# A change to a kernel

A Trainium2 kernel in raw Bass. Each change is traced through the code before it is run; then its result is given, and at the end why.

## The inputs

From the reference program:

~~~python
kernel_name = 'mk_adj_preln_d2_adj_r2_4b2689'
~~~

The reference program's inputs, by name, type and shape:

~~~text
x: float32 [4096, 128]
adj: float32 [4096, 4096]
L0_gnn_kernel: float32 [128, 128]
L0_gnn_bias: float32 [128]
L0_gnn_beta: float32 [4096]
L1_gnn_W_msg: float32 [128, 128]
L1_gnn_b_msg: float32 [128]
L1_gnn_W_q: float32 [128, 128]
L1_gnn_W_k: float32 [128, 128]
L1_gnn_gate_bias: float32 []
L1_gnn_W_upd: float32 [256, 128]
L1_gnn_b_upd: float32 [128]
L1_gnn_ln_gamma: float32 [128]
L1_gnn_ln_beta: float32 [128]
~~~

## The kernel

This version passes the check below. Parts that the changes do not touch are left out, as marked.

~~~python
import concourse.bass as bass
from concourse import mybir
from contextlib import ExitStack
P = 128
N = 4096
F = 128
CHUNKS = N // P
BLOCKS = 4
W = N // BLOCKS
HALF = 512
# ... lines 11 to 22 stand in the diff
NS, NN = len(SPLIT_IN_GROUP), len(NATIVE_IN_GROUP)
SPLIT0 = [c for c in range(CHUNKS) if c % GROUP in SPLIT_IN_GROUP]
NATIVE0 = [c for c in range(CHUNKS) if c % GROUP in NATIVE_IN_GROUP]
NSPLIT = len(SPLIT0)
POOL0 = [c for c in SPLIT0 if c % GROUP in LO_BY_POOL]
DVE0 = [c for c in SPLIT0 if c % GROUP in LO_BY_DVE]
DVE1 = [c for c in range(CHUNKS) if c % GROUP in HI_BY_DVE]
ACT1 = [c for c in range(CHUNKS) if c not in DVE1]
LN_EPS = 1e-5
F32 = mybir.dt.float32
F32R = mybir.dt.float32r
ALU = mybir.AluOpType
ACT = mybir.ActivationFunctionType
class Slots:
    def __init__(self, start, project, residual, shift, relu, turn, turned, message, msg_copy, msg_lo,
                 msg_turn, m_hi, m_lo):
        self.start, self.project, self.residual, self.shift, self.relu = start, project, residual, shift, relu
        self.turn, self.turned, self.message, self.msg_copy, self.msg_lo = turn, turned, message, msg_copy, msg_lo
        self.msg_turn, self.m_hi, self.m_lo = msg_turn, m_hi, m_lo
IN_LAYER0 = Slots([1, 15], project=0, residual=3, shift=5, relu=5, turn=4, turned=7, message=6, msg_copy=9,
# ... lines 43 to 49 stand in the diff
def gnn_kernel(nc, x, adj_t, weights, rows, cols, out):
    ctx = ExitStack()
    with ctx:
        def sb(name, shape, dt=F32):
            return ctx.enter_context(nc.sbuf_tensor(name, shape, dt))
        def pb(name, shape):
            return ctx.enter_context(nc.psum_tensor(name, shape, F32))
# ... lines 57 to 66 stand in the diff
        hq_lo = sb("hq_lo", [P, HQ], F32R)
        x1 = sb("x1", [P, CHUNKS, F])
        u1 = sb("u1", [P, CHUNKS, F])
        msg_hi = sb("msg_hi", [P, CHUNKS, F], F32R)
# ... lines 71 to 76 stand in the diff
        msgt_f = sb("msgt_f", [P, HALF])
        node_c = sb("node_c", [P, HALF])
        fin_rows = [node_a[:, :, :], msgt_f[:, :].rearrange("p (a f) -> p a f", a=SUBS)]
        fin_out = [node_b[:, :], node_c[:, :]]
        w_sb = sb("w_sb", [P, 6, F])
        W0, WMSG, WU_H, WU_A, WQ_T, WK_T = (w_sb[:, k, :] for k in range(6))
        rows_sb = sb("rows_sb", [P, 4 * F + 1])
        BIAS0, B_UPD, GAMMA, BETA_LN = (rows_sb[:, k * F:(k + 1) * F] for k in range(4))
        GATE_BIAS = rows_sb[:, 4 * F:4 * F + 1]
        cols_sb = sb("cols_sb", [P, CHUNKS + 1])
        B_MSG = cols_sb[:, CHUNKS:CHUNKS + 1]
        g_hi = sb("g_hi", [P, F], F32R)
        g_lo = sb("g_lo", [P, F], F32R)
        ident = sb("ident", [P, P])
        ones = sb("ones", [P, 1])
        minus_half = sb("minus_half", [P, GROUP])
        eps = sb("eps", [P, GROUP])
        stats_sb = sb("stats_sb", [P, 2 * SUBS, 6])
        mean_var_sb = sb("mean_var_sb", [P, 2 * SUBS, 2])
        ve_sb = sb("ve_sb", [P, 3, 2 * SUBS])
        def ln_half(hb):
            rows_h = slice(hb * SUBS, (hb + 1) * SUBS)
# ... lines 99 to 112 stand in the diff
        w_landed = sem("w_landed")
        rows_landed = sem("rows_landed")
        cols_landed = sem("cols_landed")
        adj_landed = [sem(f"adj_landed{r}") for r in range(RING)]
        consts_ready = sem("consts_ready")
        ident_zeroed = sem("ident_zeroed")
        ident_ready = sem("ident_ready")
        bn_done = sem("bn_done")
        stats_ready = sem("stats_ready")
        eps_added = sem("eps_added")
# ... lines 123 to 128 left out
        g_ready = sem("g_ready")
        g_hi_ready = sem("g_hi_ready")
        g_lo_ready = sem("g_lo_ready")
        diag_added = sem("diag_added")
        deg_added = sem("deg_added")
        adj_hi_ready = sem("adj_hi_ready")
        adj_lo_pool = sem("adj_lo_pool")
        adj_lo_dve = sem("adj_lo_dve")
        adj_used = sem("adj_used")
# ... lines 138 to 155 left out
        sig_ready = sem("sig_ready")
        squared = sem("squared")
        gate_ready = sem("gate_ready")
        gate_hi_act = sem("gate_hi_act")
        gate_hi_dve = sem("gate_hi_dve")
        gate_lo_ready = sem("gate_lo_ready")
        gate_used = sem("gate_used")
        updated = sem("updated")
        summed = sem("summed")
        frelu_ready = sem("frelu_ready")
# ... lines 166 to 171 stand in the diff
            return ap[:, e * P:(e + 1) * P]
        def half(ap, k):
            return ap[:, k * HALF:(k + 1) * HALF]
        def h_split(c, part):
            return part[:, SPLIT0.index(c) * F:(SPLIT0.index(c) + 1) * F]
        def half_nodes(ap, b, hb):
            return ap[:, bass.ds(b * (W // P) + hb * SUBS, SUBS), :]
        def half_cols(ap, b, hb):
            return ap[:, bass.ds(b * W + hb * HALF, HALF)]
        def pair_of(c):
            return (c // 2) % RING
# ... lines 183 to 188 stand in the diff
            else:
                eng.wait_ge(adj_lo_dve, b * len(DVE0) + DVE0.index(c) + 1)
        def wait_gate_hi(eng, b, c):
            if c in ACT1:
                eng.wait_ge(gate_hi_act, b * len(ACT1) + ACT1.index(c) + 1)
            else:
                eng.wait_ge(gate_hi_dve, b * len(DVE1) + DVE1.index(c) + 1)
        def prev(b, c, back, first):
            if first and c < back:
                return None
            return b * CHUNKS + (c - back + 1)
# ... lines 200 to 207 stand in the diff
                    if layer == 1:
# ... lines 209 to 219 stand in the diff
                    load(0, b, p)
            for p in range(PAIRS):
                load(1, 0, p, first=True)
            def store(b, hb):
                sp.wait_ge(scaled, 3 * (2 * b + hb + 1))
                dst = out[bass.ds(2 * b + hb, 1)].rearrange("o p n -> (o p) n")
                sp.dma_start(dst, fin_out[hb]).then_inc(out_stored, 16)
            with sp.Fori(1, BLOCKS) as b:
                for p in range(PAIRS):
                    load(1, b, p)
                    for hb in range(2):
                        if p == (FIN_START[hb] + SL_FNORM + 3) // 2 + RING:
                            store(b - 1, hb)
            for hb in range(2):
                store(BLOCKS - 1, hb)
            sp.wait_ge(out_stored, 16 * HALVES)
        @block.tensor
        def _(pe):
            def split_products(dst, w_hi, w_lo, m_hi, m_lo, start, stop, before_lo=None):
                for k, (wt, mv) in enumerate([(w_hi, m_hi), (w_lo, m_hi), (w_hi, m_lo)]):
                    if k == 2 and before_lo is not None:
                        before_lo()
                    for hf in range(2):
                        mm = pe.matmul(half(dst, hf), wt, mv(hf), start=start and k == 0, stop=stop and k == 2)
                return mm
            pe.wait_ge(w_landed, 16)
            pe.matmul(SCR0[:, 0:F], WQ_T, WK_T, start=True, stop=True).then_inc(g_ready, 1)
            def tile0(b, c, first):
                if first and c % GROUP == 0:
                    pe.wait_ge(h_ready, c // GROUP + 1)
# ... lines 250 to 256 stand in the diff
                        mm = pe.matmul(half(agg_ps, hf), h_f32[:, NATIVE0.index(c), :],
                                       half(adj[:, pair_of(c), c % 2, :], hf), start=start, stop=stop)
                else:
                    s = SPLIT0.index(c)
                    if start and not first:
# ... lines 262 to 269 stand in the diff
                for hb in range(2):
                    at, r = slot - sl.start[hb], 2 * b + hb
# ... lines 272 to 278 stand in the diff
                        else:
                            pe.wait_ge(g_lo_ready, 1)
                        if hb == 0:
                            for e in range(W // P):
                                pe.matmul(SCR1[:, e:e + 1], sub(deg_block, e), ones[:, 0:1], start=True, stop=True)
                        for e in range(SUBS):
                            mm = pe.matmul(sub(SCR0, e), sub(agg_sb, hb * SUBS + e), W0, start=True, stop=True)
                        mm.then_inc(projected, 1)
                    if at == sl.turn:
                        pe.wait_ge(h2_ready, r + 1)
                        for e in range(SUBS):
                            mm = pe.transpose(sub(SCR0, e), node_a[:, e, :], ident[:, :])
                        mm.then_inc(h2_turned, 1)
                    if at == sl.message:
                        pe.wait_ge(h2t_ready, r + 1)
                        pe.matmul(SCR1, WMSG, node_b[:, :], start=True, stop=True).then_inc(msgt_ready, 1)
                        for e in range(SUBS):
                            mm = pe.matmul(sub(SCR0, e), sub(node_b, e), WU_H, start=True, stop=True)
                        mm.then_inc(msgt_ready, 1)
                    if at == sl.msg_turn:
                        pe.wait_ge(u1_ready, r + 1)
                        pe.wait_ge(msgt_copied, 2 * (r + 1))
                        for e in range(SUBS):
                            mm = pe.transpose(sub(SCR0, e), sub(msgt_f, e), ident[:, :])
                        mm.then_inc(msg_turned, 1)
            def query(b_next):
                for k, (wt, mv) in enumerate([(g_hi, msgt_hi), (g_lo, msgt_hi), (g_hi, msgt_lo)]):
                    for hf in range(2):
                        mm = pe.matmul(half(scr, hf), wt[:, :], half_cols(mv, b_next, hf), start=k == 0, stop=k == 2)
                mm.then_inc(q_ready, 1)
            def logits(b, c, first):
                if c == 0:
                    pe.wait_ge(q_lo_ready, b + 1)
                if first and c in (0, 24, 28):
                    pe.wait_ge(msgt_split, HALVES if c == 28 else HALVES - 1 if c == 24 else HALVES - 2)
                free = prev(b, c, 2, first)
                if free is not None:
                    pe.wait_ge(sig_ready, free)
                par = b % 2
                split_products(logit_ps[:, c % 2, :], sub(msgt_hi, c), sub(msgt_lo, c),
                               lambda hf: half_cols(hq_hi, par, hf),
                               lambda hf: half_cols(hq_lo, par, hf), True, True).then_inc(logit_ready, 1)
            def aggregate(b, c, first):
                t = b * CHUNKS + c
                if c == 0:
                    pe.wait_ge(sum_copied, 2 * (BLOCKS + b))
                if first and c in (0, 24, 28):
# ... lines 326 to 333 stand in the diff
                    at, r = slot - start[hb], 2 * b + hb
                    if at == SL_UPDATE:
                        pe.wait_ge(sum_copied, 2 * (BLOCKS + b + 1))
                        pe.wait_ge(q_lo_ready, b + 2)
                        for e in range(SUBS):
                            mm = pe.matmul(sub(half(scr, hb), e), sub(agg_sb, hb * SUBS + e), WU_A, start=True, stop=True)
                        mm.then_inc(updated, 1)
            for c in range(CHUNKS):
                tile0(0, c, True)
            pe.wait_ge(ident_ready, 1)
            with pe.Fori(1, BLOCKS) as b:
# ... lines 345 to 349 left out
            for c in range(CHUNKS):
                logits(0, c, True)
                if c >= LAG:
                    aggregate(0, c - LAG, True)
                epilogue0(BLOCKS - 1, c, IN_LAYER1)
# ... lines 355 to 357 left out
            with pe.Fori(1, BLOCKS) as b:
                for c in range(CHUNKS):
                    logits(b, c, False)
                    if c >= LAG:
                        aggregate(b, c - LAG, False)
                    else:
                        aggregate(b - 1, CHUNKS - LAG + c, False)
                    epilogue1(b - 1, c)
                    if c == SL_Q:
                        pe.wait_ge(summed, 2 * b)
                        query((b + 1) % BLOCKS)
            for c in range(CHUNKS - LAG, CHUNKS):
                aggregate(BLOCKS - 1, c, False)
            for slot in range(SL_FNORM + 2):
                epilogue1(BLOCKS - 1, slot, FIN_START_LAST)
        @block.scalar
        def _(act):
            act.dma_start(rows_sb[:, :], rows.partition_broadcast(P)).then_inc(rows_landed, 16)
            act.dma_start(cols_sb[:, :], cols).then_inc(cols_landed, 16)
            act.dma_start(w_sb[:, :, :], weights).then_inc(w_landed, 16)
            def h_group(g):
                _, _, _, rstd, shift = ln_group(g)
                act.wait_ge(shift_ready, g + 1)
                for k in range(GROUP):
                    c = g * GROUP + k
                    dst = (h_f32[:, NATIVE0.index(c), :] if c in NATIVE0
                           else u1[:, g * NS + SPLIT_IN_GROUP.index(k), :])
                    i = act.activation(dst, x1[:, c, :], ACT.Relu, bias=shift[:, k:k + 1], scale=rstd[:, k:k + 1])
                i.then_inc(h_ready, 1)
                act.wait_ge(h_ready, g + 1)
                act.activation(hq_hi[:, g * NS * F:(g + 1) * NS * F],
                               u1[:, g * NS:(g + 1) * NS, :].rearrange("p a f -> p (a f)"),
# ... lines 390 to 400 stand in the diff
                for hf in halves:
                    act.activation(half(agg_sb, hf), half(agg_ps, hf), ACT.Copy).then_inc(sum_copied, 1)
            def epilogue0(b, slot, sl):
                for hb in range(2):
                    at, r = slot - sl.start[hb], 2 * b + hb
                    if at == sl.relu:
                        act.wait_ge(shift_ready, N_GROUPS + r + 1)
                        _, _, _, rstd, shift = ln_half(hb)
                        for e in range(SUBS):
                            i = act.activation(node_a[:, e, :], x1[:, bass.ds(b * (W // P) + hb * SUBS + e, 1), :],
                                               ACT.Relu, bias=shift[:, e:e + 1], scale=rstd[:, e:e + 1])
                        i.then_inc(h2_ready, 1)
                    if at == sl.turned:
                        act.wait_ge(h2_turned, r + 1)
                        act.activation(node_b[:, :], SCR0, ACT.Copy).then_inc(h2t_ready, 1)
                    if at == sl.msg_copy:
# ... lines 417 to 420 left out
                    if at == sl.m_hi:
                        act.wait_ge(msg_turned, r + 1)
                        act.activation(half_nodes(msg_hi, b, hb),
                                       SCR0.rearrange("p (a f) -> p a f", a=SUBS), ACT.Copy).then_inc(msg_hi_ready, 1)
            def q_hi(b_next):
                act.wait_ge(q_ready, b_next + 1)
                act.activation(hq_hi[:, bass.ds((b_next % 2) * W, W)], scr[:, :], ACT.Copy).then_inc(q_hi_ready, 1)
            def square(b, c):
                landed(act, 1, b, c)
                pair = adj[:, pair_of(c), :, :]
# ... lines 431 to 449 stand in the diff
                    at, r = slot - start[hb], 2 * b + hb
                    if at == SL_FRELU:
                        act.wait_ge(summed, r + 1)
                        act.activation(fin_rows[hb], fin_rows[hb], ACT.Relu).then_inc(frelu_ready, 1)
                    if at == SL_FNORM:
                        act.wait_ge(shift_ready, N_GROUPS + HALVES + r + 1)
                        _, _, _, rstd, shift = ln_half(hb)
                        for e in range(SUBS):
                            i = act.activation(sub(fin_out[hb], e), fin_rows[hb][:, e, :], ACT.Identity,
# ... lines 459 to 469 stand in the diff
                for c in range(CHUNKS):
                    if c in SPLIT0:
                        adj_hi(b, c, False)
                    if c == 0:
                        copy_sums(adj_used, b * CHUNKS)
                    epilogue0(b - 1, c, IN_LAYER0)
            copy_sums(adj_used, BLOCKS * CHUNKS)
            act.wait_ge(rows_landed, 16)
            q_hi(0)
            square(0, 0)
            for c in range(CHUNKS):
                sigmoid(0, c, True)
                if c - 1 in ACT1:
                    gate_hi(0, c - 1, True)
                if c % 2 == 0 and c + 2 < CHUNKS:
                    square(0, c + 2)
                epilogue0(BLOCKS - 1, c, IN_LAYER1)
                if c == SL_Q_HI:
                    q_hi(1)
            with act.Fori(1, BLOCKS) as b:
                for c in range(CHUNKS):
                    if c == 0:
# ... lines 492 to 500 stand in the diff
                        square(b, c + 2)
                    epilogue1(b - 1, c)
                    if c == SL_Q_HI:
                        q_hi(b + 1)
# ... lines 505 to 511 stand in the diff
        @block.vector
        def _(dve):
            dve.memset(ones[:, :], 1.0).then_inc(consts_ready, 1)
            dve.memset(minus_half[:, :], -0.5).then_inc(consts_ready, 1)
            dve.memset(eps[:, :], LN_EPS).then_inc(consts_ready, 1)
            def partial_stats(parts, ln):
                for k, part in enumerate(parts):
                    i = dve.bn_stats(ln[0][:, k, :], part)
                i.then_inc(bn_done, 1)
# ... lines 521 to 528 left out
            def layer_shift(n, ln):
                dve.wait_ge(rstd_ready, n + 1)
                dve.scalar_tensor_tensor(out=ln[4], in0=ln[1][:, :, 0], scalar=-1.0,
                                         in1=ln[3], op0=ALU.mult, op1=ALU.mult).then_inc(shift_ready, 1)
            def x_stats(g):
                dve.wait_ge(x_landed[g], 16)
                layer_stats([x1[:, g * GROUP + k, :] for k in range(GROUP)], g, ln_group(g))
            def h_lo(g):
                dve.wait_ge(h_hi_ready, g + 1)
                cols_g = slice(g * NS * F, (g + 1) * NS * F)
# ... lines 539 to 578 stand in the diff
                    if at == sl.residual:
                        dve.wait_ge(projected, r + 1)
                        if hb == 0:
                            dve.reciprocal(inv_deg[:, :], SCR1[:, 0:W // P]).then_inc(inv_ready, 1)
                            dve.wait_ge(inv_ready, b + 1)
                            if b == 0:
                                dve.wait_ge(bias_added, N_GROUPS)
                        for e in range(SUBS):
                            c = b * (W // P) + hb * SUBS + e
                            i = dve.scalar_tensor_tensor(
                                out=x1[:, c, :], in0=sub(SCR0, e), scalar=inv_deg[:, hb * SUBS + e:hb * SUBS + e + 1],
                                in1=x1[:, c, :], op0=ALU.mult, op1=ALU.add)
                        i.then_inc(x1_ready, 1)
                        dve.wait_ge(x1_ready, r + 1)
                        layer_stats([x1[:, b * (W // P) + hb * SUBS + e, :] for e in range(SUBS)], N_GROUPS + r,
                                    ln_half(hb))
                    if at == sl.shift:
                        layer_shift(N_GROUPS + r, ln_half(hb))
                    if at == sl.msg_copy:
                        dve.wait_ge(msgt_ready, 2 * r + 2)
                        dve.tensor_tensor(half_nodes(u1, b, hb), SCR0.rearrange("p (a f) -> p a f", a=SUBS),
                                          B_UPD.unsqueeze(1).broadcast_to([P, SUBS, F]), ALU.add).then_inc(u1_ready, 1)
                    if at == sl.msg_lo:
                        dve.wait_ge(msgt_copied, 2 * (r + 1))
                        dve.tensor_tensor(half_cols(msgt_lo, b, hb), msgt_f[:, :],
                                          half_cols(msgt_hi, b, hb).bitcast(F32), ALU.subtract).then_inc(msgt_split, 1)
                    if at == sl.m_lo:
                        dve.wait_ge(msg_hi_ready, r + 1)
                        dve.tensor_tensor(half_nodes(msg_lo, b, hb), SCR0.rearrange("p (a f) -> p a f", a=SUBS),
                                          half_nodes(msg_hi, b, hb).bitcast(F32), ALU.subtract).then_inc(msg_split, 1)
            def q_lo(b_next):
                dve.wait_ge(q_hi_ready, b_next + 1)
                at = bass.ds((b_next % 2) * W, W)
                dve.tensor_tensor(hq_lo[:, at], scr[:, :], hq_hi[:, at].bitcast(F32),
                                  ALU.subtract).then_inc(q_lo_ready, 1)
            def gates(b, c):
# ... lines 615 to 636 stand in the diff
                    if at == SL_SUM:
                        dve.wait_ge(updated, r + 1)
                        dve.tensor_tensor(fin_rows[hb], half(scr, hb).rearrange("p (a f) -> p a f", a=SUBS),
                                          half_nodes(u1, b, hb), ALU.add).then_inc(summed, 1)
                    if at == SL_FSTATS:
                        dve.wait_ge(frelu_ready, r + 1)
                        partial_stats([fin_rows[hb][:, e, :] for e in range(SUBS)], ln_half(hb))
                        if isinstance(b, int):
                            dve.wait_ge(bn_done, N_GROUPS + HALVES + r + 1)
                            whole_stats(SUBS, ln_half(hb))
                    if at == SL_FSTATS + 1 and not isinstance(b, int):
# ... lines 648 to 658 stand in the diff
                        epilogue0(b - 1, c, IN_LAYER0)
            q_lo(0)
# ... lines 661 to 667 stand in the diff
                if c == SL_Q_LO:
                    q_lo(1)
            with dve.Fori(1, BLOCKS) as b:
                for c in range(CHUNKS):
                    stats_wait(b - 1, c)
                    gates(b, c)
                    if c >= 1:
                        gate_lo(b, c - 1)
# ... lines 676 to 682 stand in the diff
            gate_lo(BLOCKS - 1, CHUNKS - 1)
            for slot in range(SL_FNORM + 2):
                epilogue1(BLOCKS - 1, slot, FIN_START_LAST)
        @block.gpsimd
        def _(pool):
            pool.memset(ident[:, :], 0.0).then_inc(ident_zeroed, 1)
            pool.wait_ge(ident_zeroed, 1)
            pool.affine_select(out=ident[:, :], in_=ident[:, :], compare_op=ALU.not_equal, fill=1.0, base=0,
                               pattern=[[-1, P]], channel_multiplier=1).then_inc(ident_ready, 1)
            pool.wait_ge(consts_ready, 3)
            def inv_std(n, ln):
                rows_n = ln[2].shape[1]
                pool.wait_ge(stats_ready, n + 1)
# ... lines 696 to 711 stand in the diff
                    pool.wait_ge(h_ready, g + 1)
                    here = x1[:, g * GROUP:(g + 1) * GROUP, :]
                    pool.tensor_tensor(here, here, BIAS0.unsqueeze(1).broadcast_to([P, GROUP, F]),
                                       ALU.add).then_inc(bias_added, 1)
# ... lines 716 to 722 stand in the diff
            for hb in range(2):
                inv_std(N_GROUPS + 2 * (BLOCKS - 1) + hb, ln_half(hb))
            def output_step(step, y, other, r):
                pool.tensor_tensor(y, y, other, [ALU.mult, ALU.add, ALU.add][step]).then_inc(scaled, 1)
                if step < 2:
                    pool.wait_ge(scaled, 3 * r + step + 1)
            with pool.Fori(0, BLOCKS) as b:
                for hb in range(2):
                    r = 2 * b + hb
                    inv_std(N_GROUPS + HALVES + r, ln_half(hb))
                    y = fin_out[hb].rearrange("p (a f) -> p a f", a=SUBS)
                    pool.wait_ge(norm_ready, r + 1)
                    output_step(0, y, GAMMA.unsqueeze(1).broadcast_to([P, SUBS, F]), r)
                    output_step(1, y, BETA_LN.unsqueeze(1).broadcast_to([P, SUBS, F]), r)
                    output_step(2, y, half_nodes(x1, b, hb), r)
def kernel(x, adj, L0_gnn_kernel, L0_gnn_bias, L0_gnn_beta, L1_gnn_W_msg, L1_gnn_b_msg, L1_gnn_W_q, L1_gnn_W_k,
# ... lines 739 to 744 left out
    groups = CHUNKS // GROUP
    arrays = {
        "in_x": a(x).reshape(groups, GROUP, P, F).transpose(0, 2, 1, 3),
        "in_adj_t": a(adj).reshape(BLOCKS, W, PAIRS, 2, P).transpose(0, 2, 4, 3, 1),
        "in_weights": _np.stack([a(L0_gnn_kernel), a(L1_gnn_W_msg), a(L1_gnn_W_upd)[:F], a(L1_gnn_W_upd)[F:],
# ... lines 750 to 758 left out
    out = nc.dram_tensor("out_0", (2 * BLOCKS, P, HALF), _mybir.dt.float32, kind="ExternalOutput").ap()
    gnn_kernel(nc, *args, out)
    got = _run(nc, [arrays], core_ids=[0]).results[0]["out_0"]
    return got.reshape(2 * BLOCKS, P, SUBS, F).transpose(0, 2, 1, 3).reshape(N, F)
~~~

## The check

Each version is built for the chip and then run in the instruction-level simulator with its race detector on. The run must end, and the outputs must be finite and agree with the reference within bounds. A version can fail by a data race, a semaphore race, a deadlock, NaN or inf, wrong values, a read of memory that it has not written, or a refusal by the build. The simulator fills memory that was never written with NaN and refuses most reads of bytes that still belong to an earlier tile.

## Change 1, to the kernel above

~~~diff
--- before.py
+++ after.py
@@ -11,12 +11,13 @@
 SUBS = HALF // P
 PAIRS = CHUNKS // 2
 RING = 4
-GATE_RING = 4
-SPLIT_RING = 2
-LAG = 2
+SIG_RING = 2
+HI_RING = 4
+LO_RING = 2
+LAG = 3
 GROUP = 8
-LO_BY_POOL = [1, 2, 4, 5, 7]
-LO_BY_DVE = [3]
+LO_BY_POOL = [1, 3, 4, 6, 7]
+LO_BY_DVE = []
 SPLIT_IN_GROUP = sorted(LO_BY_POOL + LO_BY_DVE)
 HI_BY_DVE = [1, 4, 6]
 NATIVE_IN_GROUP = [k for k in range(GROUP) if k not in SPLIT_IN_GROUP]
@@ -43,7 +44,7 @@
                   msg_lo=10, msg_turn=8, m_hi=11, m_lo=12)
 IN_LAYER1 = Slots([1, 12], project=0, residual=1, shift=2, relu=3, turn=4, turned=5, message=6, msg_copy=7,
                   msg_lo=8, msg_turn=8, m_hi=9, m_lo=10)
-FIN_START = [2, 12]
+FIN_START = [3, 13]
 FIN_START_LAST = [0, 1]
 (SL_UPDATE, SL_SUM, SL_FRELU, SL_FSTATS, SL_FSHIFT, SL_FNORM) = 1, 2, 3, 4, 6, 7
 SL_Q, SL_Q_HI, SL_Q_LO = 24, 25, 26
@@ -57,10 +58,9 @@
         def sem(name):
             return ctx.enter_context(nc.semaphore(name))
         adj = sb("adj", [P, RING, 2, W])
-        gate = sb("gate", [P, GATE_RING, W])
-        tile_hi = sb("tile_hi", [P, SPLIT_RING, W], F32R)
-        tile_lo = sb("tile_lo", [P, SPLIT_RING, W], F32R)
-        deg_block = gate[:, 3, :]
+        sig = sb("sig", [P, SIG_RING, W])
+        tile_hi = sb("tile_hi", [P, HI_RING, W], F32R)
+        tile_lo = sb("tile_lo", [P, LO_RING, W], F32R)
         h_f32 = sb("h_f32", [P, len(NATIVE0), F])
         HQ = max(2 * W, NSPLIT * F)
         hq_hi = sb("hq_hi", [P, HQ], F32R)
@@ -71,6 +71,7 @@
         msg_lo = sb("msg_lo", [P, CHUNKS, F], F32R)
         msgt_hi = sb("msgt_hi", [P, N], F32R)
         msgt_lo = sb("msgt_lo", [P, N], F32R)
+        deg_block = sig[:, 1, :]
         agg_sb = sb("agg_sb", [P, W])
         node_a = sb("node_a", [P, SUBS, F])
         node_b = sb("node_b", [P, HALF])
@@ -99,14 +100,14 @@
             return (stats_sb[:, rows_h, :], mean_var_sb[:, rows_h, :], ve_sb[:, 0, rows_h], ve_sb[:, 1, rows_h],
                     ve_sb[:, 2, rows_h])
         def ln_group(g):
-            room = gate[:, 0, 11 * GROUP * g:11 * GROUP * (g + 1)]
+            room = agg_sb[:, 11 * GROUP * g:11 * GROUP * (g + 1)]
             return (room[:, 0:6 * GROUP].rearrange("p (k s) -> p k s", s=6),
                     room[:, 6 * GROUP:8 * GROUP].rearrange("p (k s) -> p k s", s=2),
                     room[:, 8 * GROUP:9 * GROUP], room[:, 9 * GROUP:10 * GROUP], room[:, 10 * GROUP:11 * GROUP])
         inv_deg = sb("inv_deg", [P, W // P])
         agg_ps = pb("agg_ps", [P, W])
         logit_ps = pb("logit_ps", [P, 2, W])
-        deg_sum = logit_ps[:, 1, :]
+        deg_sum = logit_ps[:, :, :]
         scr = pb("scr", [P, W])
         SCR0, SCR1 = scr[:, 0:HALF], scr[:, HALF:W]
         x_landed = [sem(f"x_landed{g}") for g in range(CHUNKS // GROUP)]
@@ -166,6 +167,7 @@
         norm_ready = sem("norm_ready")
         scaled = sem("scaled")
         out_stored = sem("out_stored")
+        DEG_STEPS = PAIRS + 1
         N_GROUPS = CHUNKS // GROUP
         HALVES = 2 * BLOCKS
         def sub(ap, e):
@@ -183,6 +185,18 @@
         def landed(eng, layer, b, c):
             eng.wait_ge(adj_landed[pair_of(c)],
                         (b + layer * BLOCKS) * (16 * PAIRS // RING) + 16 * (c // 2 // RING + 1))
+        def diagonal_ready(eng, b, c, first):
+            landed(eng, 0, b, c)
+            p = c // 2
+            if first and p < 2:
+                eng.wait_ge(diag_added, 2 * p + 2)
+            elif p >= 2:
+                eng.wait_ge(deg_added, b * DEG_STEPS + p - 1)
+        def place_free(eng, b, s, ring, first):
+            if s >= ring:
+                eng.wait_ge(adj_used, b * CHUNKS + SPLIT0[s - ring] + 1)
+            elif not first:
+                eng.wait_ge(adj_used, (b - 1) * CHUNKS + SPLIT0[s - ring] + 1)
         def wait_adj_lo(eng, b, c):
             if c in POOL0:
                 eng.wait_ge(adj_lo_pool, b * len(POOL0) + POOL0.index(c) + 1)
@@ -200,8 +214,6 @@
         block = ctx.enter_context(nc.Block())
         @block.sync
         def _(sp):
-            for g in range(N_GROUPS):
-                sp.dma_start(x1[:, g * GROUP:(g + 1) * GROUP, :], x[g]).then_inc(x_landed[g], 16)
             def load(layer, b, p, first=False):
                 done = b * CHUNKS + 2 * (p - RING) + 2
                 if first and p < RING:
@@ -209,11 +221,16 @@
                         sp.wait_ge(adj_used, BLOCKS * CHUNKS + done)
                 elif layer == 0:
                     sp.wait_ge(adj_used, done)
+                    old = (p - RING) % PAIRS
+                    step = 1 if old == 0 else old if old < PAIRS - 1 else old + 1
+                    sp.wait_ge(deg_added, (b if p >= RING else b - 1) * DEG_STEPS + step)
                 else:
-                    sp.wait_ge(gate_ready, done)
+                    sp.wait_ge(gate_lo_ready, done)
                 src = adj_t[bass.ds(b, 1), p].rearrange("o p g i -> (o p) g i")
                 sp.dma_start(adj[:, p % RING, :, :], src).then_inc(adj_landed[p % RING], 16)
             for p in range(PAIRS):
+                if p < N_GROUPS:
+                    sp.dma_start(x1[:, p * GROUP:(p + 1) * GROUP, :], x[p]).then_inc(x_landed[p], 16)
                 load(0, 0, p, first=True)
             with sp.Fori(1, BLOCKS) as b:
                 for p in range(PAIRS):
@@ -250,7 +267,7 @@
                     pe.wait_ge(h_lo_ready, c // GROUP + 1)
                 start, stop = c == 0, c == CHUNKS - 1
                 if c in NATIVE0:
-                    pe.wait_ge(deg_added, b * (CHUNKS - 1) + max(c, 1))
+                    diagonal_ready(pe, b, c, first)
                     for hf in range(2):
                         if start and not first:
                             pe.wait_ge(sum_copied, 2 * (b - 1) + hf + 1)
@@ -262,8 +279,8 @@
                         pe.wait_ge(sum_copied, 2 * b)
                     pe.wait_ge(adj_hi_ready, b * NSPLIT + s + 1)
                     mm = split_products(agg_ps, h_split(c, hq_hi), h_split(c, hq_lo),
-                                        lambda hf: half(tile_hi[:, s % SPLIT_RING, :], hf),
-                                        lambda hf: half(tile_lo[:, s % SPLIT_RING, :], hf), start, stop,
+                                        lambda hf: half(tile_hi[:, s % HI_RING, :], hf),
+                                        lambda hf: half(tile_lo[:, s % LO_RING, :], hf), start, stop,
                                         lambda: wait_adj_lo(pe, b, c))
                 mm.then_inc(adj_used, 1)
             def epilogue0(b, slot, sl):
@@ -272,7 +289,7 @@
                     if at == sl.project:
                         pe.wait_ge(sum_copied, 2 * b + 2)
                         if hb == 0:
-                            pe.wait_ge(deg_added, (b + 1) * (CHUNKS - 1))
+                            pe.wait_ge(deg_added, (b + 1) * DEG_STEPS)
                         if not (isinstance(b, int) and b == 0 and hb == 0):
                             pe.wait_ge(msg_split, r)
                             pe.wait_ge(msgt_copied, 2 * r)
@@ -326,8 +343,8 @@
                     pe.wait_ge(msg_split, HALVES if c == 28 else HALVES - 1 if c == 24 else HALVES - 2)
                 wait_gate_hi(pe, b, c)
                 split_products(agg_ps, msg_hi[:, c, :], msg_lo[:, c, :],
-                               lambda hf: half(tile_hi[:, c % SPLIT_RING, :], hf),
-                               lambda hf: half(tile_lo[:, c % SPLIT_RING, :], hf), c == 0, c == CHUNKS - 1,
+                               lambda hf: half(tile_hi[:, c % HI_RING, :], hf),
+                               lambda hf: half(tile_lo[:, c % LO_RING, :], hf), c == 0, c == CHUNKS - 1,
                                lambda: pe.wait_ge(gate_lo_ready, t + 1)).then_inc(gate_used, 1)
             def epilogue1(b, slot, start=FIN_START):
                 for hb in range(2):
@@ -390,11 +407,9 @@
                                ACT.Copy).then_inc(h_hi_ready, 1)
             def adj_hi(b, c, first):
                 s = SPLIT0.index(c)
-                act.wait_ge(deg_added, b * (CHUNKS - 1) + max(c, 1))
-                if not (first and s < SPLIT_RING):
-                    before = SPLIT0[s - SPLIT_RING] if s >= SPLIT_RING else SPLIT0[s - SPLIT_RING] - CHUNKS
-                    act.wait_ge(adj_used, b * CHUNKS + before + 1)
-                act.activation(tile_hi[:, s % SPLIT_RING, :], adj[:, pair_of(c), c % 2, :],
+                diagonal_ready(act, b, c, first)
+                place_free(act, b, s, HI_RING, first)
+                act.activation(tile_hi[:, s % HI_RING, :], adj[:, pair_of(c), c % 2, :],
                                ACT.Copy).then_inc(adj_hi_ready, 1)
             def copy_sums(done, count, halves=(0, 1)):
                 act.wait_ge(done, count)
@@ -431,19 +446,19 @@
                 act.activation(pair, pair, ACT.Square).then_inc(squared, 1)
             def sigmoid(b, c, first):
                 act.wait_ge(logit_ready, b * CHUNKS + c + 1)
-                free = prev(b, c, GATE_RING, first)
+                free = prev(b, c, SIG_RING, first)
                 if free is not None:
-                    act.wait_ge(gate_lo_ready, free)
-                if first and c == 3:
+                    act.wait_ge(gate_ready, free)
+                if first and c == 1:
                     act.wait_ge(projected, HALVES - 1)
-                act.activation(gate[:, c % GATE_RING, :], logit_ps[:, c % 2, :], ACT.Sigmoid,
+                act.activation(sig[:, c % SIG_RING, :], logit_ps[:, c % 2, :], ACT.Sigmoid,
                                bias=GATE_BIAS, scale=float(F) ** -0.5).then_inc(sig_ready, 1)
-            def gate_hi(b, c, first):
+            def gate_hi(b, c, first=False):
                 act.wait_ge(gate_ready, b * CHUNKS + c + 1)
-                free = prev(b, c, SPLIT_RING, first)
+                free = prev(b, c, HI_RING, first)
                 if free is not None:
                     act.wait_ge(gate_used, free)
-                act.activation(tile_hi[:, c % SPLIT_RING, :], gate[:, c % GATE_RING, :],
+                act.activation(tile_hi[:, c % HI_RING, :], adj[:, pair_of(c), c % 2, :],
                                ACT.Copy).then_inc(gate_hi_act, 1)
             def epilogue1(b, slot, start=FIN_START):
                 for hb in range(2):
@@ -459,11 +474,12 @@
                                                bias=shift[:, e:e + 1], scale=rstd[:, e:e + 1])
                         i.then_inc(norm_ready, 1)
             h_group(0)
-            act.wait_ge(g_ready, 1)
-            act.activation(g_hi[:, :], SCR0[:, 0:F], ACT.Copy).then_inc(g_hi_ready, 1)
             for c in range(CHUNKS):
-                if c % GROUP == 0 and c // GROUP + 1 < N_GROUPS:
-                    h_group(c // GROUP + 1)
+                if c in (1, 3, 5):
+                    h_group(c // 2 + 1)
+                if c == 5:
+                    act.wait_ge(g_ready, 1)
+                    act.activation(g_hi[:, :], SCR0[:, 0:F], ACT.Copy).then_inc(g_hi_ready, 1)
                 if c in SPLIT0:
                     adj_hi(0, c, True)
             with act.Fori(1, BLOCKS) as b:
@@ -492,9 +508,9 @@
                         square(b, 0)
                     sigmoid(b, c, False)
                     if c - 1 in ACT1:
-                        gate_hi(b, c - 1, False)
+                        gate_hi(b, c - 1)
                     if c == 0 and CHUNKS - 1 in ACT1:
-                        gate_hi(b - 1, CHUNKS - 1, False)
+                        gate_hi(b - 1, CHUNKS - 1)
                     if c == LAG - 1:
                         copy_sums(gate_used, b * CHUNKS)
                     if c % 2 == 0 and c + 2 < CHUNKS:
@@ -505,7 +521,7 @@
                     if c == CHUNKS - 2:
                         act.wait_ge(out_stored, 32 * b)
             if CHUNKS - 1 in ACT1:
-                gate_hi(BLOCKS - 1, CHUNKS - 1, False)
+                gate_hi(BLOCKS - 1, CHUNKS - 1)
             copy_sums(gate_used, BLOCKS * CHUNKS)
             for slot in range(SL_FNORM + 2):
                 epilogue1(BLOCKS - 1, slot, FIN_START_LAST)
@@ -539,40 +555,49 @@
                 dve.tensor_tensor(hq_lo[:, cols_g], u1[:, g * NS:(g + 1) * NS, :].rearrange("p a f -> p (a f)"),
                                   hq_hi[:, cols_g].bitcast(F32), ALU.subtract).then_inc(h_lo_ready, 1)
             x_stats(0)
-            x_stats(1)
             layer_shift(0, ln_group(0))
-            x_stats(2)
-            layer_shift(1, ln_group(1))
-            x_stats(3)
-            layer_shift(2, ln_group(2))
-            layer_shift(3, ln_group(3))
-            h_lo(0)
-            dve.wait_ge(g_hi_ready, 1)
-            dve.tensor_tensor(g_lo[:, :], SCR0[:, 0:F], g_hi[:, :].bitcast(F32), ALU.subtract).then_inc(g_lo_ready, 1)
             dve.wait_ge(cols_landed, 16)
             dve.wait_ge(ident_ready, 1)
-            def add_degree(b, c):
-                landed(dve, 0, b, c)
-                here = adj[:, pair_of(c), c % 2, :]
-                if c // (W // P) == b:
-                    e = c % (W // P)
-                    dve.scalar_tensor_tensor(out=sub(here, e), in0=ident[:, :], scalar=cols_sb[:, c:c + 1],
-                                             in1=sub(here, e), op0=ALU.mult, op1=ALU.add).then_inc(diag_added, 1)
-                    dve.wait_ge(diag_added, c + 1)
-                if c == 0:
+            landed(dve, 0, 0, 0)
+            def add_beta(p):
+                for c in (2 * p, 2 * p + 1):
+                    at = sub(adj[:, pair_of(c), c % 2, :], c % (W // P))
+                    dve.scalar_tensor_tensor(out=at, in0=ident[:, :], scalar=cols_sb[:, c:c + 1], in1=at,
+                                             op0=ALU.mult, op1=ALU.add).then_inc(diag_added, 1)
+            def add_degree(b, p):
+                here = adj[:, p % RING, :, :]
+                if (p + 1) // (W // P // 2) == b and p + 1 < PAIRS:
+                    landed(dve, 0, b, 2 * p + 2)
+                    add_beta(p + 1)
+                if p in (0, PAIRS - 1):
                     return
-                before = adj[:, pair_of(0), 0, :] if c == 1 else deg_sum
-                if b or c > 1:
-                    dve.wait_ge(deg_added, b * (CHUNKS - 1) + c - 1)
-                dst = deg_sum if c < CHUNKS - 1 else deg_block
-                if c == CHUNKS - 1 and b > 0:
+                landed(dve, 0, b, 2 * p)
+                if p // (W // P // 2) == b:
+                    dve.wait_ge(diag_added, 2 * p + 2)
+                done = b * DEG_STEPS + p - 1
+                if done:
+                    dve.wait_ge(deg_added, done)
+                dve.tensor_tensor(deg_sum, adj[:, 0, :, :] if p == 1 else deg_sum, here,
+                                  ALU.add).then_inc(deg_added, 1)
+            def finish_degrees(b):
+                last = adj[:, (PAIRS - 1) % RING, :, :]
+                landed(dve, 0, b, CHUNKS - 1)
+                if b == BLOCKS - 1:
+                    dve.wait_ge(diag_added, CHUNKS)
+                if b > 0:
                     dve.wait_ge(projected, 2 * b - 1)
-                dve.tensor_tensor(dst, before, here, ALU.add).then_inc(deg_added, 1)
+                dve.wait_ge(deg_added, (b + 1) * DEG_STEPS - 3)
+                dve.tensor_tensor(deg_block, deg_sum[:, 0, :], last[:, 0, :], ALU.add).then_inc(deg_added, 1)
+                dve.wait_ge(deg_added, (b + 1) * DEG_STEPS - 2)
+                dve.tensor_tensor(deg_block, deg_block, last[:, 1, :], ALU.add).then_inc(deg_added, 1)
+                dve.wait_ge(deg_added, (b + 1) * DEG_STEPS - 1)
+                dve.tensor_tensor(deg_block, deg_sum[:, 1, :], deg_block, ALU.add).then_inc(deg_added, 1)
             def adj_lo(b, c):
                 s = SPLIT0.index(c)
                 dve.wait_ge(adj_hi_ready, b * NSPLIT + s + 1)
-                dve.tensor_tensor(tile_lo[:, s % SPLIT_RING, :], adj[:, pair_of(c), c % 2, :],
-                                  tile_hi[:, s % SPLIT_RING, :].bitcast(F32), ALU.subtract).then_inc(adj_lo_dve, 1)
+                place_free(dve, b, s, LO_RING, b == 0)
+                dve.tensor_tensor(tile_lo[:, s % LO_RING, :], adj[:, pair_of(c), c % 2, :],
+                                  tile_hi[:, s % HI_RING, :].bitcast(F32), ALU.subtract).then_inc(adj_lo_dve, 1)
             def epilogue0(b, slot, sl):
                 for hb in range(2):
                     at, r = slot - sl.start[hb], 2 * b + hb
@@ -615,22 +640,25 @@
                 t = b * CHUNKS + c
                 dve.wait_ge(squared, b * PAIRS + c // 2 + 1)
                 dve.wait_ge(sig_ready, t + 1)
-                g = gate[:, c % GATE_RING, :]
-                dve.tensor_tensor(g, g, adj[:, pair_of(c), c % 2, :], ALU.mult).then_inc(gate_ready, 1)
+                g = adj[:, pair_of(c), c % 2, :]
+                dve.tensor_tensor(g, g, sig[:, c % SIG_RING, :], ALU.mult).then_inc(gate_ready, 1)
             def stats_wait(b, slot):
                 for hb in range(2):
                     if slot == FIN_START[hb] + SL_FSTATS + 1:
                         dve.wait_ge(bn_done, N_GROUPS + HALVES + 2 * b + hb + 1)
-            def gate_hi(b, c, first):
+            def gate_hi(b, c, first=False):
                 dve.wait_ge(gate_ready, b * CHUNKS + c + 1)
-                free = prev(b, c, SPLIT_RING, first)
+                free = prev(b, c, HI_RING, first)
                 if free is not None:
                     dve.wait_ge(gate_used, free)
-                dve.tensor_copy(tile_hi[:, c % SPLIT_RING, :], gate[:, c % GATE_RING, :]).then_inc(gate_hi_dve, 1)
-            def gate_lo(b, c):
+                dve.tensor_copy(tile_hi[:, c % HI_RING, :], adj[:, pair_of(c), c % 2, :]).then_inc(gate_hi_dve, 1)
+            def gate_lo(b, c, first=False):
                 wait_gate_hi(dve, b, c)
-                dve.tensor_tensor(tile_lo[:, c % SPLIT_RING, :], gate[:, c % GATE_RING, :],
-                                  tile_hi[:, c % SPLIT_RING, :].bitcast(F32), ALU.subtract).then_inc(gate_lo_ready, 1)
+                free = prev(b, c, LO_RING, first)
+                if free is not None:
+                    dve.wait_ge(gate_used, free)
+                dve.tensor_tensor(tile_lo[:, c % LO_RING, :], adj[:, pair_of(c), c % 2, :],
+                                  tile_hi[:, c % HI_RING, :].bitcast(F32), ALU.subtract).then_inc(gate_lo_ready, 1)
             def epilogue1(b, slot, start=FIN_START):
                 for hb in range(2):
                     at, r = slot - start[hb], 2 * b + hb
@@ -648,11 +676,24 @@
                         whole_stats(SUBS, ln_half(hb))
                     if at == SL_FSHIFT:
                         layer_shift(N_GROUPS + HALVES + r, ln_half(hb))
+            add_beta(0)
+            h_lo(0)
             for b in range(BLOCKS):
                 for c in range(CHUNKS):
-                    if b == 0 and c % GROUP == SUBS and c // GROUP + 1 < N_GROUPS:
-                        h_lo(c // GROUP + 1)
-                    add_degree(b, c)
+                    if b == 0 and c % 2 == 0 and c // 2 < N_GROUPS - 1:
+                        g = c // 2 + 1
+                        x_stats(g)
+                        layer_shift(g, ln_group(g))
+                    if b == 0 and c in (3, 5, 7):
+                        h_lo(c // 2)
+                    if b == 0 and c == 6:
+                        dve.wait_ge(g_hi_ready, 1)
+                        dve.tensor_tensor(g_lo[:, :], SCR0[:, 0:F], g_hi[:, :].bitcast(F32),
+                                          ALU.subtract).then_inc(g_lo_ready, 1)
+                    if c % 2 == 0:
+                        add_degree(b, c // 2)
+                    if c == CHUNKS - 1:
+                        finish_degrees(b)
                     if c - 1 in DVE0:
                         adj_lo(b, c - 1)
                     if b:
@@ -661,7 +702,7 @@
             for c in range(CHUNKS):
                 gates(0, c)
                 if c >= 1:
-                    gate_lo(0, c - 1)
+                    gate_lo(0, c - 1, True)
                 if c in DVE1:
                     gate_hi(0, c, True)
                 epilogue0(BLOCKS - 1, c, IN_LAYER1)
@@ -676,7 +717,7 @@
                     else:
                         gate_lo(b - 1, CHUNKS - 1)
                     if c in DVE1:
-                        gate_hi(b, c, False)
+                        gate_hi(b, c)
                     epilogue1(b - 1, c)
                     if c == SL_Q_LO:
                         q_lo(b + 1)
@@ -696,16 +737,18 @@
                 pool.tensor_tensor(ln[2], ln[1][:, :, 1], eps[:, 0:rows_n], ALU.add).then_inc(eps_added, 1)
                 pool.wait_ge(eps_added, n + 1)
                 pool.tensor_tensor(ln[3], ln[2], minus_half[:, 0:rows_n], ALU.pow).then_inc(rstd_ready, 1)
-            def adj_lo(b, c):
+            def adj_lo(b, c, first):
                 s = SPLIT0.index(c)
                 pool.wait_ge(adj_hi_ready, b * NSPLIT + s + 1)
-                pool.tensor_tensor(tile_lo[:, s % SPLIT_RING, :], adj[:, pair_of(c), c % 2, :],
-                                   tile_hi[:, s % SPLIT_RING, :].bitcast(F32), ALU.subtract).then_inc(adj_lo_pool, 1)
-            for g in range(N_GROUPS):
-                inv_std(g, ln_group(g))
+                place_free(pool, b, s, LO_RING, first)
+                pool.tensor_tensor(tile_lo[:, s % LO_RING, :], adj[:, pair_of(c), c % 2, :],
+                                   tile_hi[:, s % HI_RING, :].bitcast(F32), ALU.subtract).then_inc(adj_lo_pool, 1)
+            inv_std(0, ln_group(0))
             for c in range(CHUNKS):
+                if c % 2 == 0 and c // 2 + 1 < N_GROUPS:
+                    inv_std(c // 2 + 1, ln_group(c // 2 + 1))
                 if c in POOL0:
-                    adj_lo(0, c)
+                    adj_lo(0, c, True)
                 if c % GROUP == GROUP - 1:
                     g = c // GROUP
                     pool.wait_ge(rows_landed, 16)
@@ -716,7 +759,7 @@
             with pool.Fori(1, BLOCKS) as b:
                 for c in range(CHUNKS):
                     if c in POOL0:
-                        adj_lo(b, c)
+                        adj_lo(b, c, False)
                     for hb in range(2):
                         if c == IN_LAYER0.start[hb] + IN_LAYER0.residual:
                             inv_std(N_GROUPS + 2 * (b - 1) + hb, ln_half(hb))
~~~

### Trace

1. Hunks in order.
- Constants: the gate ring splits into SIG_RING=2, HI_RING=4, LO_RING=2; LAG=3; POOL lo tiles become [1,3,4,6,7] and DVE lo is empty.
- FIN_START moves to [3,13].
- `gate` becomes `sig`, and `tile_hi` has 4 places. `deg_block` is `sig[:,1,:]`, `ln_group` moves to `agg_sb`, and `deg_sum` is all of `logit_ps`.
- DEG_STEPS=17; new helpers `diagonal_ready` and `place_free`.
- SP: x loads are interleaved, layer 0 gains a `deg_added` wait, layer 1 waits `gate_lo_ready`.
- PE, ACT: new waits and ring indices; the layer-1 gate is made in `adj`.
- ACT, DVE, POOL: the start is interleaved by group.
- DVE: degrees are summed by pair, then `finish_degrees`. POOL: `place_free` is added.

2. Space. `gate` 16 KiB becomes `sig` 8, and `tile_hi` grows from 8 to 16: net zero. `h_f32` grows from 8 to 12 tiles (+2 KiB), and each hq buffer shrinks from 3072 to 2560 columns (-4 KiB in all). PSUM: `agg_ps` 2 banks, `logit_ps` 4, `scr` 2, which is 8. It fits.

3. Startup cycle? ACT `h_group(1)` at c=1 needs DVE's shift 1 at c=0, which needs POOL's `inv_std(1)` at its c=0. `h_group(2)` at c=3 needs DVE c=2 and POOL c=2; POOL's `adj_lo(0,1)` before that needs ACT `adj_hi(0,1)`, which follows `h_group(1)`. Group 3 has the same shape with POOL's `adj_lo(0,3)`. DVE's `g_hi_ready` wait at c=6 needs ACT c=5, whose earlier `adj_hi(0,4)` needs `deg_added` 1, made at DVE c=2. No cycle. `ln_group` uses 4*88=352 columns of `agg_sb`, before the first `copy_sums`.

4. Degree counts. p=1..14 give 14 increments, and `finish_degrees` gives 3: 17 per block. p=1 waits b*17, p=14 waits b*17+13. Finish waits b*17+14, +15, +16. PE's project waits (b+1)*17. All agree. Each `tensor_tensor` has at most one PSUM input, so the Trainium skill's one-PSUM-input limit holds.

5. Diagonal. `add_beta(p)` is issued in `add_degree(b,p-1)` before the add that raises `deg_added` to b*17+p-1, which is what readers wait on. p=0 and p=1 of the first block wait `diag_added` 2 and 4. For p=15, b=3 the wait is 51+14, after `add_beta(15)`. Closed.

6. Who waits for pair 0 on DVE? For b=0, `landed(dve, 0, 0, 0)` stands ahead of the loop. For b=1: `add_degree(1,0)` tests (0+1)//4==1, false, then `if p in (0, PAIRS - 1): return`. `add_degree(1,1)` calls `landed(dve, 0, b, 2 * p)`, only `adj_landed[1]` >= 64+16. It waits `deg_added` 17, its own count. Then `adj[:, 0, :, :] if p == 1` reads pair 0's slot. The removed `add_degree` waited for every c, c=0 included.

7. Could another wait cover it? DVE's `epilogue0(0, c)` does nothing in slots 0 to 3: the first residual is at slot 1+3=4. DVE0 is empty, so no `adj_hi_ready` wait either. SP issues pair 1 after `adj_used` >= 32-4 and `deg_added` >= 13, and never waits for pair 0's landing. The Trainium skill (DMA page) says that DMAs of one queue are not FIFO in completion and that only the full count of a DMA's own semaphore shows its data landed. So DMA write of block b pair 0 and DVE read are unordered for b=1,2,3.

8. Layer-0 reload against degree reads. p=0 of block b: old=12, step 12 of block b-1. p=3: old=15, step 16, after both reads of `last`. p=4: old=0, step 1, the add that reads pair 0. p=5: old=1, step 1. These close.

9. First layer-1 loads, p<4. The wait is only `adj_used` >= 128+2*(p-4)+2: 122, 124, 126, 128. No `deg_added` wait. Is DVE's old read ordered?
- p=0, slot 0, pair 12: PE at slot 15+8=23 waits `u1_ready`, made by DVE at slot 24 after `add_degree(3,12)` was issued. PE's later tiles follow it, so this one is covered.
- p=3, slot 3, pair 15: `adj_used` 128 includes tile 31, whose `adj_hi` waits `deg_added` 51+14=65. The reads of `last[:, 0, :]` and `last[:, 1, :]` give 66 and 67. DVE's last epilogue increment is `msg_split` at slot 27, earlier than finish. PE waits for none of these before tile 31. So the DMA into slot 3 is not ordered after the DVE reads.
- p=1, pair 13: tiles up to 27 wait only 51+12, and DVE's add at c=26 gives 51+13. Open as well.

10. Tile rings. `place_free` for s=4 on `tile_hi` waits tile SPLIT0[0]; in later blocks s=0 waits SPLIT0[-4] of b-1, and NSPLIT=20 divides by 4 and 2, so the slots match. The gate rings use `prev(...,4)` and `prev(...,2)` on `gate_used`; CHUNKS=32 divides too. `sig` reuse waits `gate_ready` two back. Its reuse after `deg_block` waits `projected` >= 7 at c=1, and PE increments 7 after the `SCR1` matmuls of block 3. Closed.

11. Layer-1 `adj` reuse. The gate is written in `adj`; hi copies and then `gate_lo` read it, and SP waits `gate_lo_ready`, which is after `gate_hi`. For p=4, done=2 covers both tiles of pair 0. Closed.

12. PSUM. `logit_ps` is first written by `logits` after `q_lo_ready` 1, which DVE raises after `finish_degrees(3)`. Closed.

13. Weighing. Two unordered pairs remain on `adj`: the block-b pair 0 load against DVE's p=1 read (earliest, from b=1), and the layer-1 prologue loads into slots 1 to 3 against the last degree reads. Values may come out right by timing, but no semaphore orders them, and the race detector is on. The expected outcome is a data race in SBUF, first at `adj[:, 0, :, :]` in block 1.

Verdict before the run: it fails with a data race (chance of passing: 7 in 100).

### Result

The version failed with a data race.

~~~text
RaceCondition: Single-core race (core 0)
WRITE(adj) without proper synchronization with prior op READ(adj) which is DVE instruction #268, but this WRITE is only synchronized with DVE instructions through #264. The current op is SDMA packets on HWDGE queue of SP (qSPDynamicHW) engines 0,1,2,3,4,5,6,7,8,9,10,11,12,13,14,15 (#69 on engine 0).
Prior Instruction I-3794 : DVE TensorTensor wait:S[deg_added]>=63 out=[dt.float32@logit_ps_set:[[2048, 128], [1, 2048]]] in=[dt.float32@logit_ps_set:[[2048, 128], [1, 2048]], dt.float32@adj_set+2048:[[8192, 128], [1, 2048]]] op=AluOpType.add  update:S[deg_added]++1
Current Instruction I-286 :  SP DMACopy wait:S[adj_used]>=124 out=[dt.float32@adj_set+2048:[[8192, 128], [1, 2048]]] in=[dt.float32@in_adj_t_set+262144:[[2048, 128], [1, 2048]]] queue=qSPDynamicHW mode=Copy oob_is_err=True cce_op=AluOpType.bypass single_packet=False ant_dge_precooked=True  update:S[adj_landed1]+=16
~~~

## Trying a fix

Step 9 found this under p=1: the SP write at `adj_used` 124 meets pair 13's DVE read, which waits `deg_added` 63 and raises 64. The prologue loads need degree counts of block 3; step 6's missing pair 0 landing wait is mended too.

~~~diff
--- before.py
+++ after.py
@@ -220,4 +220,5 @@
                     if layer == 1:
                         sp.wait_ge(adj_used, BLOCKS * CHUNKS + done)
+                        sp.wait_ge(deg_added, (BLOCKS - 1) * DEG_STEPS + PAIRS - RING + p + p // (RING - 1))
                 elif layer == 0:
                     sp.wait_ge(adj_used, done)
@@ -572,4 +573,6 @@
                 if p in (0, PAIRS - 1):
                     return
+                if p == 1:
+                    landed(dve, 0, b, 0)
                 landed(dve, 0, b, 2 * p)
                 if p // (W // P // 2) == b:
~~~

The four prologue loads now wait `deg_added` 63, 64, 65 and 67, the counts raised by the last degree reads of pairs 12 to 15. DVE reaches 67 without any layer-1 load, so no cycle arises. The pair 0 wait precedes step 1, which gates that slot's next load. No space is added. The remaining risk is a fault in the new layer-1 rings, which the stopped run may not have reached; their counts look closed. Chance of passing: 84 in 100.

The patched version passed the check.

The run confirms that the layer-1 prologue loads no longer overtake the degree reads; the patched version was not run on a chip. The patch cures the fault, but the `landed(dve, 0, b, 0)` line is redundant, so "missing pair 0 landing wait" is false. By step 9, p=0 was covered too. The first loads lose freedom to start before the sums. Higher counts in `diagonal_ready` are another place; slot 3 would still need 67.

## Why change 1 failed

The rule comes from the message and the code: a DMA write needs a semaphore path from an earlier read of the same bytes by a compute engine other than the one that issues the DMA. In the earlier kernel, readers waited for `b * (CHUNKS - 1) + max(c, 1)`, a count that included their own tile's add, so `adj_used` also covered DVE. A run on a chip could give wrong sums too (none was made), because the code leaves the overwrite free to land during the read.

The trace in hindsight. The forecast was right. Step 9 decided it; its openings at slots 1 to 3 are what the patched version closes, and only slot 1 is reported.

Step 7 is false in "DMA write of block b pair 0 and DVE read are unordered", and too strict in "only the full count of a DMA's own semaphore shows its data landed". Both loads span 128 partitions, so both use all 16 engines. The Trainium skill's DMA page says that each semaphore increment lands after every earlier write from that engine, so the full `adj_landed[1]` count covers pair 0. The checker also went past the pair 0 reads of blocks 1 to 3 of layer 0 without objecting. The patched version adds a direct wait there, so its pass does not test this point.

Step 13 repeats the error in "Two unordered pairs remain" and "first at `adj[:, 0, :, :]` in block 1"; the first report is slot 1 at the layer-1 prologue.

To carry over. When readers' waits on a shared progress semaphore are lowered, recheck every buffer reload that relied on those readers to cover a third engine's read, the switch between phases included. For a DMA that seems to lack its own wait, check whether the full count of a later DMA of the same queue, on the same engines, covers it.
